# A change to a kernel

A Trainium2 kernel in Tile. Each change is traced through the code before it is run; then its result is given, and at the end why.

## The inputs

From the reference program:

~~~python
kernel_name = 'mk_adaln_d1_jaxref_r4_a8c630'
_drawn_inputs = setup_inputs
def setup_inputs(seed: int=0):
    np.random.seed(seed)
    _w = jnp.asarray
    def _L0_attn_setup():
        import jax, jax.numpy as jnp
        import numpy as np
        B, S, DIM = (2, 512, 256)
        H, DH = (16, 64)
        WIN = 128
        key = jax.random.key(seed)
        k1, k2, k3 = jax.random.split(key, 3)
        x = jax.random.normal(k1, (B, S, DIM), dtype=jnp.float32)
        Wqkv = jax.random.normal(k2, (DIM, 3 * H * DH), dtype=jnp.float32) * DIM ** (-0.5)
        Wout = jax.random.normal(k3, (H * DH, DIM), dtype=jnp.float32) * (H * DH) ** (-0.5)
        return {'x': x, 'Wqkv': Wqkv, 'Wout': Wout}
    _L0_attn_in = _L0_attn_setup()
    def _L0_ffn_setup():
        import math
        import jax, jax.numpy as jnp
        import numpy as np
        B, L, D, FF, E, K = (4, 512, 256, 1024, 8, 2)
        CAPACITY_FACTOR = 1.25
        T = B * L
        CAP = math.ceil(CAPACITY_FACTOR * T * K / E)
        key = jax.random.key(seed)
        ks = jax.random.split(key, 7)
        return {'h': jax.random.normal(ks[0], (B, L, D), dtype=jnp.float32), 'gate_w': 0.02 * jax.random.normal(ks[1], (E, D), dtype=jnp.float32), 'gate_b': jnp.zeros((E,), dtype=jnp.float32), 'W1': 0.02 * jax.random.normal(ks[2], (E, D, FF), dtype=jnp.float32), 'b1': jnp.zeros((E, FF), dtype=jnp.float32), 'W2': 0.02 * jax.random.normal(ks[3], (E, FF, D), dtype=jnp.float32), 'b2': jnp.zeros((E, D), dtype=jnp.float32)}
    _L0_ffn_in = _L0_ffn_setup()
    _L0_c = _w((lambda *s: np.random.randn(*s).astype(np.float32) * 0.05)(2, 256))
    _L0_wmod = _w((lambda *s: np.random.randn(*s).astype(np.float32) * 0.05)(256, 6 * 256) * 256 ** (-0.5))
    _d = {'L0_attn_x': _L0_attn_in['x'], 'L0_attn_Wqkv': _L0_attn_in['Wqkv'], 'L0_attn_Wout': _L0_attn_in['Wout'], 'L0_ffn_gate_w': _L0_ffn_in['gate_w'], 'L0_ffn_gate_b': _L0_ffn_in['gate_b'], 'L0_ffn_W1': _L0_ffn_in['W1'], 'L0_ffn_b1': _L0_ffn_in['b1'], 'L0_ffn_W2': _L0_ffn_in['W2'], 'L0_ffn_b2': _L0_ffn_in['b2'], 'L0_c': _L0_c, 'L0_wmod': _L0_wmod}
    _x0 = _d['L0_attn_x']
    _d['L0_attn_x'] = jax.random.normal(jax.random.fold_in(jax.random.key(seed), 1), (2, 2048, 256), dtype=_x0.dtype)
    del _x0
    return _d
def setup_inputs(seed=0):
    import zlib
    import numpy as np
    out = dict(_drawn_inputs(seed))
    spreads = {'L0_ffn_gate_b': (0.0, 0.8), 'L0_ffn_b1': (0.0, 0.8), 'L0_ffn_b2': (0.0, 0.8)}
    factors = {'L0_ffn_gate_w': 5.811, 'L0_ffn_W1': 7.522, 'L0_ffn_W2': 6.024}
    for name, (base, spread) in spreads.items():
        noise = np.random.default_rng([zlib.crc32(name.encode()), seed]).standard_normal(out[name].shape)
        drawn = base * np.exp(spread * noise) if base else spread * noise
        out[name] = jnp.asarray(drawn.astype(out[name].dtype))
    for name, factor in factors.items():
        out[name] = (out[name] * factor).astype(out[name].dtype)
    return out
~~~

## The kernel

This version passes the check below. Parts that the changes do not touch are left out, as marked.

~~~python
from contextlib import ExitStack
import concourse.bass as bass
import concourse.tile as tile
from concourse import mybir
from concourse._compat import with_exitstack
from concourse.masks import make_identity
FP = mybir.dt.float32
FR = mybir.dt.float32r
I32 = mybir.dt.int32
AF = mybir.ActivationFunctionType
ALU = mybir.AluOpType
AX = mybir.AxisListType
PSUM = bass.MemoryType.PSUM
DRAM = bass.MemoryType.DRAM
P = 128
EPS = 1e-5
MASKED = -1e30
LOG_TINY = -87.33654
BIG = 3.0e38
@with_exitstack
def adaln_block_kernel(
    ctx: ExitStack,
# ... lines 23 to 35 left out
):
    nc = tc.nc
    B, S, D = x.shape
    DH = 64
    H = wqkv.shape[1] // 3 // DH
    HD = H * DH
    E, _, FF = w1.shape
    CAP = 640
    KC = 2
    BUF = KC * CAP
    NSLOT = E * BUF
    T = B * S
    NT = T // P
    ND = D // P
    NP = H // 2
    NF = FF // P
    NB = BUF // P
    SBT = 2
    NG = NT // SBT
    GPB = S // P // SBT
    TS = SBT * P
    EARLY = (4 * P, 4 * P)
    WIDE = 6
    QSCALE = DH ** -0.5
    ROW = D + 2 + B * E
    TOK = D
    WGT = D + 2
    xf = x.rearrange("b s d -> (b s) d")
    of = out.rearrange("b s d -> (b s) d")
    dram = ctx.enter_context(tc.tile_pool(name="dram", bufs=1, space=DRAM))
    xbuf = dram.tile([NSLOT, ROW], FP, name="xbuf", tag="xbuf")
    const = ctx.enter_context(tc.tile_pool(name="const", bufs=1))
    bigw = ctx.enter_context(tc.tile_pool(name="bigw", bufs=1))
    stage = ctx.enter_context(tc.tile_pool(name="stage", bufs=2))
    ring = {}
    def bank(name, shape=(P, 512)):
        return ring["pool"].tile(list(shape), FP, tag="ring", name=name, bufs=ring["bufs"])
    ident = const.tile([P, P], FP, name="ident")
    gbr = const.tile([P, B, D], FP, name="gbr")
    rowd = dram.tile([B, 4, D], FP, name="rowd", tag="rowd")
    b1T = const.tile([P, E * NF], FP, name="b1T")
    tri = const.tile([P, P], FP, name="tri")
    ones = const.tile([P, P], FP, name="ones")
    gwT = const.tile([P, ND, E], FP, name="gwT")
    gbias = const.tile([P, E], FP, name="gbias")
    rev = const.tile([P, E], FP, name="rev")
    pref = const.tile([P, NT + 1, KC, E], FP, name="pref")
    tokid = const.tile([P, NT], I32, name="tokid")
    shift = const.tile([P, 2], FP, name="shift")
    fill = const.tile([P, E], I32, name="fill")
    eps = const.tile([P, SBT], FP, name="eps")
    mhalf = const.tile([P, SBT], FP, name="mhalf")
    xp = ctx.enter_context(tc.tile_pool(name="xp", bufs=3))
    cl = ctx.enter_context(tc.tile_pool(name="close", bufs=2))
    small = ctx.enter_context(tc.tile_pool(name="small", bufs=3))
    rows = {}
    def load_rows(b):
        rows["at"] = cl.tile([P, 3, D], FP, tag="rows", name=f"rows_{b}", bufs=1)
        nc.sync.dma_start(
            out=rows["at"].rearrange("p i d -> p (i d)"),
            in_=rowd[b : b + 1, 0:3, :].rearrange("a i d -> a (i d)").to_broadcast([P, 3 * D]),
        )
    def load(src, shape, name, pool=stage, tag="raw"):
        raw = pool.tile(shape, FP, tag=tag, name=f"raw_{name}")
        nc.sync.dma_start(out=raw, in_=src)
        return raw
    def upper(hi, raw, scale=None):
        return nc.scalar.copy(hi, raw) if scale is None else nc.scalar.mul(hi, raw, scale)
    def lower(hi, lo, raw, scale=None, eng=nc.vector):
        if scale is None:
            return eng.tensor_tensor(lo, raw, hi, ALU.subtract)
        return eng.scalar_tensor_tensor(lo, raw, scale, hi, ALU.mult, ALU.subtract)
    def split(hi, lo, raw):
        return upper(hi, raw), lower(hi, lo, raw)
    class Expert:
        def __init__(self, e):
            self.e, self.w, self.raws, self.pieces = e, None, {}, self.steps()
        def parts(self):
            if self.w is None:
                tag = ("big", "odd")[self.e % 2]
                self.w = bigw.tile(
                    [P, 2, ND * FF + NF * D], FR, tag=tag, name=f"we_{self.e}", bufs=1
                )
            return (
                self.w[:, :, 0 : ND * FF].rearrange("p a (k f) -> p a k f", k=ND),
                self.w[:, :, ND * FF :].rearrange("p a (k d) -> p a k d", k=NF),
            )
        def get(self, i):
            e, s = self.e, slice(i % 2 * FF // 2, (i % 2 + 1) * FF // 2)
            if i < 2:
                src, shape = w1[e, :, s].rearrange("(k p) f -> p k f", p=P), [P, ND, FF // 2]
            else:
                src, shape = w2[e, s, :].rearrange("(k p) d -> p k d", p=P), [P, NF // 2, D]
            self.raws[i] = load(src, shape, f"w_{e}_{i}")
        def use(self, i, eng):
            wa, wb = self.parts()
            if i < 2:
                s = slice(i * FF // 2, (i + 1) * FF // 2)
                hi, lo = wa[:, 0, :, s], wa[:, 1, :, s]
            else:
                s = slice((i - 2) * NF // 2, (i - 1) * NF // 2)
                hi, lo = wb[:, 0, s, :], wb[:, 1, s, :]
            raw = self.raws.pop(i)
            parts = upper(hi, raw), lower(hi, lo, raw, eng=eng)
            for part in parts:
                if self.e > 1:
                    tc.keep_in_program_order(part)
        def steps(self):
            for i in range(2):
                self.get(i)
            yield
            for i in range(4):
                self.use(i, nc.gpsimd if self.e == 1 else nc.vector)
                if i < 2:
                    self.get(i + 2)
                yield
    attn = ExitStack()
    aw = attn.enter_context(tc.tile_pool(name="attn_w", bufs=1))
    wq = bigw.tile([P, 2, ND, 3 * HD], FR, tag="big", name="wq")
    wo = aw.tile([P, 2, NP, D], FR, name="wo")
    after = aw.tile([P, P], FP, name="after")
    within = aw.tile([P, P], I32, name="within")
    kr = bigw.tile([P, 2, NP, 2 * SBT, P], FR, tag="odd", name="kr")
    cols = aw.tile([P, 2, ND, B], FP, name="cols")
    def load_x(g):
        xg = xp.tile([P, SBT, D], FP, tag="x", name=f"x_{g}")
        nc.sync.dma_start(
            out=xg, in_=xf[g * TS : (g + 1) * TS, :].rearrange("(t p) d -> p t d", p=P)
        )
        return xg
    wk = attn.enter_context(tc.tile_pool(name="work", bufs=2, reuse_waits="tile"))
    wl = attn.enter_context(tc.tile_pool(name="work_late", bufs=2, reuse_waits="tile"))
    psa = attn.enter_context(tc.tile_pool(name="psa", bufs=2, space=PSUM, reuse_waits="tile"))
    ring.update(pool=psa, bufs=6)
    def norm_stats(src, name):
        mv = small.tile([P, SBT, 2], FP, tag="mv", name=f"mv_{name}")
        for t in range(SBT):
            st = small.tile([P, 6], FP, tag="st", name=f"st_{name}_{t}")
            nc.vector.bn_stats(st, src[:, t, :])
            nc.vector.bn_aggr(mv[:, t, :], st)
        ve = small.tile([P, SBT], FP, tag="ve", name=f"ve_{name}")
        nc.gpsimd.tensor_tensor(ve, mv[:, :, 1], eps, ALU.add)
        rs = small.tile([P, SBT], FP, tag="rs", name=f"rs_{name}")
        nc.gpsimd.tensor_tensor(rs, ve, mhalf, ALU.pow)
        return mv, rs
    def passes(out_, pairs, start=True, stop=True, **kw):
        last = len(pairs) - 1
        for n, ((ah, al), (bh, bl)) in enumerate(pairs):
            for i, (a, b) in enumerate(((ah, bh), (ah, bl), (al, bh))):
                nc.tensor.matmul(
                    out=out_, lhsT=a, rhs=b,
                    start=start and n == 0 and i == 0,
                    stop=stop and n == last and i == 2, **kw,
                )
    qs, vs, xs, hs = {}, {}, {}, {}
    def keep_warm(n):
        tp = bank("idle")
        for i in range(n):
            nc.tensor.transpose(tp[:, i % 4 * P : (i % 4 + 1) * P], ident, ident)
    def norm(g):
        b = g // GPB
        xg = xs[g]
        mv, rs = norm_stats(xg, f"a{g}")
        yield
        z = wk.tile([P, SBT, D], FP, tag="t2", name=f"z_{g}")
        for t in range(SBT):
# ... lines 202 to 204 left out
            )
        yield
        tp = bank(f"tp_h{g}")
        for k in range(ND):
            for t in range(SBT):
                nc.tensor.transpose(
                    tp[:, k * TS + t * P : k * TS + (t + 1) * P], z[:, t, k * P : (k + 1) * P], ident
                )
        yield
        hT = wk.tile([P, ND, TS], FP, tag="t2", name=f"hT_{g}")
        if g == 0:
# ... lines 216 to 221 left out
        hh = wk.tile([P, ND, TS], FR, tag="hh", name=f"hh_{g}")
        hl = wk.tile([P, ND, TS], FR, tag="hl", name=f"hl_{g}")
        if g:
            yield
            nc.scalar.copy(hh, hT)
            yield
        else:
            for k in range(ND):
                nc.scalar.copy(hh[:, k, :], hT[:, k, :])
            yield
        nc.vector.tensor_tensor(hl, hT, hh, ALU.subtract)
        hs[g] = (hh, hl)
        yield
    def project_qk(g, p2, i):
        hh, hl = hs[g]
# ... lines 237 to 247 left out
        if i == 0:
            qh = wk.tile([P, 2, TS], FR, tag="qh", name=f"qh_{g}_{p2}", bufs=3)
            ql = wk.tile([P, 2, TS], FR, tag="ql", name=f"ql_{g}_{p2}", bufs=3)
# ... lines 251 to 256 left out
    def part(dh, dl, src):
        nc.scalar.copy(dh, src)
        nc.vector.tensor_tensor(dl, src, dh, ALU.subtract)
    def project_v(g, t, hf):
# ... lines 261 to 273 left out
        v = wl.tile([P, 512], FP, tag=f"v{t}{hf}", name=f"v_{g}_{t}_{hf}", bufs=1 + (t or hf))
# ... lines 275 to 281 left out
    order.__enter__()
    first = norm(0)
    start = ExitStack()
    sp = start.enter_context(tc.tile_pool(name="setup", bufs=1))
    cr = sp.tile([B * ND, P], FP, name="cr")
# ... lines 287 to 289 left out
    def load_mod(m):
        wms[m] = sp.tile([P, ND, 2 * D], FP, tag="wm", name=f"wm_{m}")
        nc.sync.dma_start(
            out=wms[m],
            in_=wmod.rearrange("(k p) f -> p k f", p=P)[:, :, 2 * m * D : (2 * m + 2) * D],
        )
    load_mod(0)
    def columns(n):
        i, j = divmod(n, 3)
        return slice(j * HD + i * HD // 2, j * HD + (i + 1) * HD // 2)
    def weights(n):
        raw = load(
            wqkv[:, columns(n)].rearrange("(k p) f -> p k f", p=P), [P, ND, HD // 2], f"wq{n}",
            *((sp, "wm") if n == 2 else ()),
        )
        hi, lo = (wq[:, m, :, columns(n)] for m in range(2))
        scale = None if n % 3 else QSCALE
        yield
        upper(hi, raw, scale)
        yield
        lower(hi, lo, raw, scale)
    def weights_out(i):
        s = slice(i * NP // 2, (i + 1) * NP // 2)
        raw = load(
            wout[i * HD // 2 : (i + 1) * HD // 2, :].rearrange("(k p) d -> p k d", p=P),
            [P, NP // 2, D], f"wo{i}",
        )
        hi, lo = (wo[:, m, s, :] for m in range(2))
        yield
        upper(hi, raw)
        yield
        lower(hi, lo, raw, eng=nc.gpsimd)
    parts_ = [weights(n) for n in range(6)] + [weights_out(i) for i in range(2)]
    def high(n):
        next(parts_[n])
    def low(n):
        next(parts_[n], None)
        if n != 2 and n < 6:
            next(parts_[n + (3 if n < 2 else 2)])
    for n in range(2):
        next(parts_[n])
    xs[1] = load_x(1)
    gw = sp.tile([E, D], FP, name="gw")
    nc.sync.dma_start(out=gw, in_=gate_w)
    b1r = sp.tile([E * NF, P], FP, name="b1r")
# ... lines 335 to 344 left out
    zero = sp.tile([P, P], FP, name="zero")
# ... lines 346 to 350 left out
    wf = sp.tile([P, P], FP, name="wf")
# ... lines 352 to 356 left out
    irev = sp.tile([P, E], I32, name="irev")
# ... lines 358 to 363 left out
    sg = sp.tile([B * ND, P], FP, name="sg")
    nc.scalar.activation(sg, cr, AF.Exp, scale=-1.0)
    nc.vector.tensor_scalar(sg, sg, 1.0, None, ALU.add)
    nc.vector.reciprocal(sg, sg)
    nc.vector.tensor_tensor(sg, sg, cr, ALU.mult)
    next(first)
    keep_warm(13)
    tp = bank("tp_c")
    nc.tensor.transpose(tp[:, 0 : B * ND], sg, ident[0 : B * ND, 0 : B * ND])
    scT = sp.tile([P, B, ND], FP, name="scT")
    nc.vector.tensor_copy(scT.rearrange("p b k -> p (b k)"), tp[:, 0 : B * ND])
    blank = sp.tile([P, ROW], FP, name="blank")
    nc.gpsimd.memset(blank, 0.0)
    nc.gpsimd.memset(blank[:, TOK : TOK + 1].bitcast(I32), 2 * T)
    def modulation(m):
        mr = bank(f"mod_{m}")
        for k in range(ND):
            nc.tensor.matmul(
                out=mr[0:B, :], lhsT=scT[:, :, k], rhs=wms[m][:, k, :],
                start=(k == 0), stop=(k == ND - 1),
            )
        return mr
    keep_warm(6)
    mr = modulation(0)
    next(parts_[2])
    wide2 = sp.tile([B, 2, D], FP, tag="wide", name="wide_0").rearrange("b i d -> b (i d)")
    next(first)
    nc.vector.tensor_copy(wide2, mr[0:B, :])
    next(first)
    keep_warm(4)
    mc = bank("mod_cols")
# ... lines 395 to 399 left out
    nc.vector.tensor_scalar(
        colf[:, ND * B : 2 * ND * B], mc[:, ND * B : 2 * ND * B], 1.0, None, ALU.add
    )
    nc.vector.tensor_copy(colf[:, 0 : ND * B], mc[:, 0 : ND * B])
    high(0)
    next(first)
    low(0)
    next(first)
    high(1)
    low(1)
# ... lines 410 to 413 left out
    sgn = sp.tile([B, D], FP, name="sgn")
    mag = sp.tile([B, D], FP, name="mag")
    def second_half():
        for n in range(3, 8):
# ... lines 418 to 420 left out
            high(n)
            yield
            low(n)
            yield
        tp = bank("tp_g")
        for k in range(ND):
# ... lines 427 to 433 left out
        nc.vector.tensor_copy(b1T, tp[:, ND * E : ND * E + E * NF])
        yield
        for g in range(2):
            mr = modulation(g + 1)
            if g == 0:
                load_mod(2)
            wide = sp.tile([B, 2, D], FP, tag="wide", name=f"wide_{g + 1}")
            gate, plain = (mr[0:B, 0:D], mr[0:B, D:]) if g == 0 else (mr[0:B, D:], mr[0:B, 0:D])
            nc.vector.tensor_scalar(sgn, gate, 0.0, 2.0, ALU.is_ge, ALU.mult)
            nc.vector.tensor_scalar(sgn, sgn, -1.0, None, ALU.add)
            nc.vector.tensor_tensor(mag, gate, sgn, ALU.mult)
            nc.vector.scalar_tensor_tensor(
# ... lines 446 to 449 left out
            else:
                nc.vector.tensor_scalar(wide[:, 0, :], plain, 1.0, None, ALU.add)
            nc.sync.dma_start(out=rowd[:, 2 * g : 2 * g + 2, :], in_=wide)
            yield
        load_rows(0)
        for b in range(B):
            nc.sync.dma_start(out=gbr[:, b, :], in_=rowd[b, 3:4, :].to_broadcast([P, D]))
    def clear(i):
        nc.sync.dma_start(
            out=xbuf[i * CAP : (i + 1) * CAP, :].rearrange("(p n) d -> p n d", p=P),
            in_=blank.rearrange("p (a d) -> p a d", a=1).to_broadcast([P, CAP // P, ROW]),
        )
    def key_blocks(g, t):
        own = (g % 2) * SBT + t
        before = (own - 1) % (2 * SBT)
        if before < own:
            return slice(before, own + 1), 0
        return slice(own, before + 1, before - own), 1
    scs, pms, mxs, dens, pTs, avs = {}, {}, {}, {}, {}, {}
    def scores(g, hp):
        first = g % GPB == 0
        qh, ql = (a[:, hp % 2, :] for a in qs[g, hp // 2])
        sc = [bank(f"sc_{g}_{hp}_{h}", (P, SBT, 2 * P)) for h in range(2)]
        for t in range(SBT):
            blk, bef = key_blocks(g, t)
            lo = P if first and t == 0 else 0
            if lo:
                blk = slice(blk.start, blk.start + 1) if bef else slice(blk.stop - 1, blk.stop)
# ... lines 478 to 488 left out
    def pack(g, hp):
        sc = scs.pop((g, hp))
        pm = wk.tile([P, 2, SBT, P], FP, tag="pm", name=f"pm_{g}_{hp}", bufs=4)
        first = g % GPB == 0
        late = []
        for h in range(2):
            blocks = sc[h].rearrange("p t (n k) -> p (t n) k", n=2)
            if first:
                ts, own, before = slice(1, 2), slice(3, 4), slice(2, 3)
            elif key_blocks(g, 0)[1]:
# ... lines 499 to 503 left out
            late.append((h, ts, n, blocks[:, before, :]))
            if first:
                blocks = sc[1 - h].rearrange("p t (n k) -> p (t n) k", n=2)
                nc.vector.tensor_tensor(pm[:, 1 - h, 0, :], blocks[:, 1, :], after, ALU.add)
# ... lines 508 to 514 left out
    def maximum(g, hp):
        mx = small.tile([P, 2, SBT], FP, tag="mx", name=f"mx_{g}_{hp}")
        nc.vector.tensor_reduce(
            mx.rearrange("p h t -> p (h t)"), pms[g, hp].rearrange("p h t k -> p (h t) k"), AX.X,
            ALU.max, negate=True,
        )
        mxs[g, hp] = mx
    def exps(g, hp, tiles):
        pm, mx = pms[g, hp], mxs[g, hp]
        if (g, hp) not in dens:
            dens[g, hp] = small.tile([P, 2, SBT], FP, tag="den", name=f"den_{g}_{hp}", bufs=4)
        den = dens[g, hp]
        for i in tiles:
            h, t = divmod(i, SBT)
            nc.scalar.activation(
                pm[:, h, t, :], pm[:, h, t, :], AF.Exp, bias=mx[:, h, t : t + 1],
                accum_out=den[:, h, t : t + 1],
            )
    def normalize(g, hp):
        pm, den = pms[g, hp], dens.pop((g, hp))
        rd = small.tile([P, 2, SBT], FP, tag="rd", name=f"rd_{g}_{hp}")
        nc.vector.reciprocal(rd, den)
        pmv = pm.rearrange("p h t k -> p (h t) k")
        nc.gpsimd.tensor_tensor(
            pmv, pmv,
            rd.rearrange("p h (t a) -> p (h t) a", a=1).to_broadcast([P, 2 * SBT, P]),
            ALU.mult,
        )
    tps = {}
    def turn(g, hp):
        pm = pms.pop((g, hp))
        tp = bank(f"tp_{g}_{hp}", (P, 2, SBT, P))
        for h in range(2):
            for t in range(SBT):
                nc.tensor.transpose(tp[:, h, t, :], pm[:, h, t, :], ident)
        tps[g, hp] = tp
    def unpack(g, hp):
        t0 = 1 if g % GPB == 0 else 0
        n = SBT - t0
        pT = wl.tile([P, 2, SBT, 2, P], FP, tag="pT", name=f"pT_{g}_{hp}")
# ... lines 555 to 565 left out
    def values(g, hp):
# ... lines 567 to 582 left out
        ah = wl.tile([P, TS], FR, tag="ah", name=f"ah_{nm}")
        al = wl.tile([P, TS], FR, tag="al", name=f"al_{nm}")
# ... lines 585 to 588 left out
    def out_project(g, hp):
        ah, al = avs.pop((g, hp))
        if hp == 0:
            pos[g] = psa.tile([P, SBT, D], FP, tag="po", name=f"po_{g}")
        for t in range(SBT):
            s = slice(t * P, (t + 1) * P)
            passes(
                pos[g][:, t, :],
                [((ah[:, s], al[:, s]), (wo[:, 0, hp, :], wo[:, 1, hp, :]))],
                start=(hp == 0 and t == 0), stop=(hp == NP - 1), skip_group_check=True,
            )
    def close(g):
        b = g // GPB
        j0 = g * SBT
        late = g >= NG - 3
        adder = nc.vector if g >= NG - 2 else nc.gpsimd
        po, xg = pos.pop(g), xs.pop(g)
        def wide2(a):
            return a.rearrange("p (t d) -> p t d", t=1).to_broadcast([P, SBT, D])
        h2 = cl.tile([P, SBT, ROW], FP, tag="h2", name=f"h2_{g}")
# ... lines 609 to 613 left out
        )
        yield
        mv, rs = norm_stats(xg, f"f{g}")
        yield
        for t in range(SBT):
            nc.vector.tensor_scalar(
# ... lines 620 to 628 left out
        )
        if g % GPB == GPB - 1 and b + 1 < B:
            load_rows(b + 1)
        yield
        tp = bank(f"tp_f{g}")
        for t in range(SBT):
# ... lines 635 to 637 left out
        h2T = cl.tile([P, SBT * ND, P], FP, tag="h2T", name=f"h2T_{g}", bufs=1)
        nc.scalar.copy(h2T.rearrange("p o t -> p (o t)"), tp)
        yield
        pl = bank(f"pl_{g}")
        for t in range(SBT):
# ... lines 643 to 647 left out
        lg = small.tile([P, SBT, E], FP, tag="lg", name=f"lg_{g}")
# ... lines 649 to 652 left out
        def tile3(name):
            return small.tile([P, SBT, E], FP, tag=name, name=f"{name}_{g}", bufs=2)
        def tile2(name, n=SBT):
            return small.tile([P, n], FP, tag=name, name=f"{name}_{g}", bufs=2)
        def wide(a):
            return a.rearrange("p (t a) -> p t a", a=1).to_broadcast([P, SBT, E])
# ... lines 659 to 662 left out
        nc.vector.tensor_tensor(d, lg, wide(top), ALU.subtract)
        nc.vector.tensor_scalar(d, d, LOG_TINY, None, ALU.max)
        yield
        ex = tile3("ex")
        nc.scalar.activation(ex, d, AF.Exp)
        oh = small.tile([P, SBT, KC, E], FP, tag="oh", name=f"oh_{g}")
        pick = small.tile([P, SBT, KC], FP, tag="pick", name=f"pick_{g}")
        for k in range(KC):
# ... lines 671 to 674 left out
            nc.vector.tensor_tensor(cand, cand, revb, ALU.mult)
            first = tile2("first")
            nc.vector.tensor_reduce(first, cand, AX.X, ALU.max)
            nc.vector.tensor_copy(pick[:, :, k], first)
            nc.vector.tensor_tensor(oh[:, :, k, :], revb, wide(first), ALU.is_equal)
            if k + 1 < KC:
                gone = tile3("gone")
                nc.vector.tensor_scalar(gone, oh[:, :, k, :], MASKED, None, ALU.mult)
                nc.vector.tensor_tensor(d, d, gone, ALU.add)
                yield
        for t in range(SBT):
            nc.vector.tensor_tensor(
                pref[:, j0 + t + 1, :, :], pref[:, j0 + t, :, :], oh[:, t, :, :], ALU.add
            )
        yield
        cnt = bank(f"cnt_{g}")
        n = SBT * KC * E
        ohf = oh.rearrange("p t k e -> p (t k e)")
        def totals(j, name):
            tot = bank(f"tot_{name}")
            nc.tensor.matmul(
                out=tot[:, 0 : KC * E], lhsT=ones,
                rhs=pref[:, j, :, :].rearrange("p k e -> p (k e)"), start=True, stop=True,
            )
            both = small.tile([P, KC, E], FP, tag="both", name=f"both_{name}", bufs=2)
            nc.vector.tensor_scalar(
                both.rearrange("p k e -> p (k e)"), tot[:, 0 : KC * E], float(CAP), None, ALU.min
            )
            total = small.tile([P, E], FP, tag="total", name=f"total_{name}", bufs=2)
            nc.vector.tensor_tensor(total, both[:, 0, :], both[:, 1, :], ALU.add)
            return total
        nc.tensor.matmul(out=cnt[:, 0:n], lhsT=tri, rhs=ohf, start=True, stop=False)
        nc.tensor.matmul(
            out=cnt[:, 0:n], lhsT=ones,
            rhs=pref[:, j0 : j0 + SBT, :, :].rearrange("p t k e -> p (t k e)"),
            start=False, stop=True,
        )
        counts = small.tile([P, n], FP, tag="counts", name=f"counts_{g}", bufs=2)
        nc.vector.tensor_copy(counts, cnt[:, 0:n])
        if g in (NG - 3, NG - 1):
            e = 0 if g < NG - 1 else 1
            total = totals(j0, g)
            nc.vector.tensor_scalar(
                shift[:, e : e + 1], total[:, e : e + 1], -1.0, float(EARLY[e]), ALU.mult, ALU.add
            )
            nc.vector.tensor_scalar(shift[:, e : e + 1], shift[:, e : e + 1], 0.0, None, ALU.max)
        yield
        sm = tile2("sm")
        nc.vector.tensor_reduce(sm, ex, AX.X, ALU.add)
        rsm = tile2("rsm")
        nc.vector.reciprocal(rsm, sm)
        wt = tile3("wt")
        nc.vector.tensor_tensor(wt, oh[:, :, 0, :], oh[:, :, 1, :], ALU.add)
        nc.vector.tensor_tensor(wt, wt, ex, ALU.mult)
        nc.vector.tensor_tensor(h2[:, :, WGT + b * E : WGT + (b + 1) * E], wt, wide(rsm), ALU.mult)
        yield
        pk = pick.rearrange("p t k -> p (t k)")
        def own(counts, name):
            mine = small.tile([P, SBT, KC, E], FP, tag="mine", name=f"{name}_mine_{g}", bufs=2)
            nc.vector.tensor_tensor(mine, counts, oh, ALU.mult)
            r = tile2(name, SBT * KC)
            nc.vector.tensor_reduce(r, mine.rearrange("p t k e -> p (t k) e"), AX.X, ALU.add)
            return r
        kept = small.tile([P, SBT, KC, E], FP, tag="kept", name=f"kept_{g}", bufs=2)
        nc.vector.tensor_scalar(
            kept.rearrange("p t k e -> p (t k e)"), counts, float(CAP), None, ALU.min
        )
        both = tile3("all")
        nc.vector.tensor_tensor(both, kept[:, :, 0, :], kept[:, :, 1, :], ALU.add)
        pos_ = own(
            both.rearrange("p t (a e) -> p t a e", a=1).to_broadcast([P, SBT, KC, E]), "pos"
        )
        rank = own(counts.rearrange("p (t k e) -> p t k e", t=SBT, k=KC), "rank")
        yield
        over = tile2("over", SBT * KC)
        nc.vector.tensor_scalar(over, rank, float(CAP), float(2 * NSLOT), ALU.is_ge, ALU.mult)
        rows_of = NSLOT
        if late:
            rows_of = NSLOT - EARLY[0]
            for e in range(1 if g < NG - 1 else 2):
                sel = tile2("sel", SBT * KC)
                nc.vector.tensor_scalar(
                    sel, pk, float((E - e) * P), shift[:, e : e + 1], ALU.is_equal, ALU.mult
                )
                nc.vector.tensor_tensor(pos_, pos_, sel, ALU.add)
        slot = tile2("slot", SBT * KC)
        nc.vector.scalar_tensor_tensor(slot, pk, float(NB), pos_, ALU.mult, ALU.subtract)
        sslot = small.tile([P, SBT * KC], I32, tag="sslot", name=f"sslot_{g}")
        nc.vector.scalar_tensor_tensor(sslot, over, -1.0, slot, ALU.add, ALU.add)
        for t in range(SBT):
            for k in range(KC):
                put = nc.gpsimd.indirect_dma_start(
                    out=xbuf[0:rows_of, :],
                    out_offset=bass.IndirectOffsetOnAxis(
                        ap=sslot[:, t * KC + k : t * KC + k + 1], axis=0
                    ),
                    in_=h2[:, t, :],
                    in_offset=None,
                    bounds_check=rows_of - 1,
                    oob_is_err=False,
                ).ins
                for other in placed:
                    tc.declare_no_dep(put, other, reason="different rows")
                placed.append(put)
        if g == NG - 1:
            total = totals(NT, "all")
            nc.vector.tensor_tensor(total[:, 0:2], total[:, 0:2], shift, ALU.add)
            nc.vector.tensor_copy(fill, total)
    LAG = 2
    items = []
    for e in range(E):
        head = 2 if e < 2 else 4 if e == E - 1 else WIDE
        ends = [0, *range(4, NB + 1, 2)] if e == 1 else [0, *range(head, NB + 1, 2)]
        items += [(e, range(lo, hi)) for lo, hi in zip(ends, ends[1:])]
    NI = len(items)
    xts, xTs, hms, yps, b2s = {}, {}, {}, {}, {}
    def narrow(q):
        return q > NI - NB // 2 + 1
    def load_b2(e):
        pool = mp if e else const
        b2s[e] = pool.tile([P, D], FP, tag="b2", name=f"b2_{e}")
        nc.sync.dma_start(out=b2s[e], in_=b2[e : e + 1, :].to_broadcast([P, D]))
    def load_slots(q, more=0):
        e, tiles = items[q]
        hi = items[q + more][1].stop
        m = hi - tiles.start
        if q < 2:
            xt = (cl if q else early).tile([P, m, ROW], FP, tag="xt", name=f"xt_{q}", bufs=1)
        else:
            w = WIDE if m > 4 or not more else 4
            xt = mp.tile([P, w, ROW], FP, tag=f"xt{w}", name=f"xt_{q}", bufs=1 if w == 4 else 3)
        r0 = (E - e) * BUF - hi * P
        nc.sync.dma_start(
            out=xt[:, 0:m, :], in_=xbuf[r0 : r0 + m * P, :].rearrange("(n p) d -> p n d", p=P)
        )
        for i in range(q, q + more + 1):
            t = items[i][1]
            xts[i] = xt[:, hi - t.stop : hi - t.start, :]
    def turn_slots(q, n0):
        tiles = items[q][1]
        if n0 == 0:
            w = len(tiles)
            if q and (w > 2 or q == 6 or items[q - 1][0] == E - 1 and items[q - 1][1].start == 0):
                w = WIDE
            xTs[q] = [
                xp.tile([P, ND, w * P], FR, tag="x", name=f"xT{i}_{q}") if q == 1 else
                (mp if q else early).tile([P, ND, w * P], FR, tag=f"xT{i}{w}", name=f"xT{i}_{q}")
                for i in range(2)
            ]
        m = min(2, len(tiles) - n0)
        if m <= 0:
            return
        tp = bank(f"tp_x{q}_{n0}")
        tpv = tp.rearrange("p (d s) -> p d s", d=ND)
        for n in range(m):
            for d in range(ND):
                turned = nc.tensor.transpose(
                    tpv[:, d, n * P : (n + 1) * P], xts[q][:, n0 + n, d * P : (d + 1) * P], ident
                )
                if q > 6:
                    tc.keep_in_program_order(turned)
        s = slice(n0 * P, (n0 + m) * P)
        split(xTs[q][0][:, :, s], xTs[q][1][:, :, s], tpv[:, :, 0 : m * P])
    def first_layer(q, f):
        e, tiles = items[q]
        wa = experts[e].parts()[0]
        xh, xl = xTs[q]
        bias = b1T[:, e * NF + f : e * NF + f + 1]
        W = len(tiles) * P
        pool, w, bufs = (mp, WIDE * P, 1) if q else (early, W, 1)
        per = w // W
        if f % per == 0:
            first_layer.at = [
                pool.tile([P, w], FR, tag=f"hm{i}", name=f"hm{i}_{q}_{f}", bufs=2 + bufs)
# ... lines 849 to 874 left out
        hms[q, f] = (hh, hl)
    def second_layer(q, f, only=None):
        e, tiles = items[q]
        wb = experts[e].parts()[1]
        hh, hl = hms[q, f]
        two = 1 if narrow(q) else 2
        if q not in yps:
            if q:
                yps[q] = [
                    pm_.tile([P, 2, D], FP, tag=f"y{i}", name=f"y{i}_{q}")
                    for i in range((len(tiles) + two - 1) // two)
                ]
            else:
                yps[q] = [psa.tile([P, 2, D], FP, tag="po", name="y0")]
        for n in range(len(tiles)):
            if only is not None and n != only:
                continue
            s = slice(n * P, (n + 1) * P)
            passes(
                yps[q][n // two][:, n % two, :],
                [((hh[:, s], hl[:, s]), (wb[:, 0, f, :], wb[:, 1, f, :]))],
                start=(f == 0 and n % two == 0), stop=(f == NF - 1), skip_group_check=True,
            )
    scales = {}
    def scale_of(q, n):
        o = WGT + items[q][0]
        pool = mp if q else early
        gw_ = pool.tile([P, D], FP, tag="gw", name=f"gw_{q}_{n}", bufs=6 if q else 2)
        wt = [xts[q][:, n, o + b * E : o + b * E + 1] for b in range(B)]
        scaled = nc.scalar.mul(gw_, gbr[:, 0, :], wt[0])
        if q not in (0, 1, 5):
            tc.keep_in_program_order(scaled)
        nc.vector.scalar_tensor_tensor(gw_, gbr[:, 1, :], wt[1], gw_, ALU.mult, ALU.add)
        tok = pool.tile([P, 1], I32, tag="tok", name=f"tok_{q}_{n}", bufs=7 if q else 2)
        nc.gpsimd.tensor_copy(tok, xts[q][:, n, TOK : TOK + 1].bitcast(I32))
        return gw_, tok
    given = {}
    ready = []
    def results(q, n0, m):
        e = items[q][0]
        two = 1 if narrow(q) else 2
        if q:
            ys = mp.tile([P, 2, D], FP, tag="ys", name=f"ys_{q}_{n0}", bufs=4)
        else:
            ys = early.tile([P, 2, D], FP, tag="ys", name=f"ys_{q}_{n0}")
        nc.vector.tensor_tensor(
            ys[:, 0:m, :], yps[q][n0 // two][:, 0:m, :],
            b2s[e].rearrange("p (a d) -> p a d", a=1).to_broadcast([P, m, D]), ALU.add,
        )
        ready.extend((q, n0 + i, ys[:, i, :]) for i in range(m))
    def give():
        for q, n, y in ready:
            gw_, tok = scales.pop((q, n))
            (nc.vector if items[q][0] == E - 1 else nc.gpsimd).tensor_tensor(y, y, gw_, ALU.mult)
            add = nc.gpsimd.indirect_dma_start(
                out=of,
                out_offset=bass.IndirectOffsetOnAxis(
                    ap=tok[:, 0:1], axis=0
                ),
                in_=y,
                in_offset=None,
                bounds_check=T - 1,
                oob_is_err=False,
                compute_op=ALU.add,
            )
            ins = add.ins
            for other in given.get(q, ()):
                tc.declare_no_dep(ins, other, reason="different rows")
            given.setdefault(q, []).append(ins)
        ready.clear()
    NU = NG * NP
    NW = NU // 2
    VALUES = [[(0, 0)], [(1, 0)], [(0, 1)], [(1, 1)]]
    LAST_VALUES = [[(0, 0), (1, 0)], [(0, 1)], [], []]
    NORM = ["0B", "1A", "1H", "1H", "2A", "2B"]
    CLOSE = ["0H", "1A", "1B", "2H", "3H", "4A", "4B", "5H", "6A", "6B", "6C"]
    LATE = {
        NG - 3: "0H 1A 1B 1V 2A 2B 2V 3A 3B 3C 3M".split(),
        NG - 2: [],
        NG - 1: [],
    }
    SECOND = "0B 0M 0M 0C 1B 1S 1V 2H 3H 3V 4A 4A 5A 5A".split()
    places, closes = {}, {}
    def place(work, w, at):
        for a in at:
            places.setdefault((w + int(a[0]), a[1]), []).append(work)
    for g in range(NG):
        if g:
            place(norm(g), (g - 1) * (NP // 2), NORM)
        closes[g] = close(g)
        place(closes[g], g * (NP // 2) + 6, LATE.get(g, CLOSE))
    def layers(q):
        for f in range(NF + LAG):
            if f < NF:
                first_layer(q, f)
            if f >= LAG:
                second_layer(q, f - LAG)
            n = f - 8 + 2 * q if q < 2 else f
            if 0 <= n < len(items[q][1]):
                scales[q, n] = scale_of(q, n)
            yield
        for n0 in range(0, len(items[q][1]), 2):
            results(q, n0, 2)
    experts = {e: Expert(e) for e in range(2)}
    place(experts[0].pieces, NW - 4, ["0A"])
    def go(w, at):
        for work in places.pop((w, at), ()):
            next(work, None)
    def pair(w):
        return [divmod(u, NP) for u in (2 * w, 2 * w + 1)] if 0 <= w < NW else [None, None]
    def iteration(w):
        g, p2 = divmod(w, NP // 2)
        if p2 == NP // 2 - 1 and g and g + 2 < NG:
            xs[g + 2] = load_x(g + 2)
        for i in range(2 * w - 2, 2 * w):
            if 0 <= i < E * KC:
                clear(i)
        new, old, turned, done = pair(w), pair(w - 1), pair(w - 2), pair(w - 3)
        ahead = [divmod(i, NP // 2) for i in range(w + 1, NW if w == NW - 3 else w + 2)]
        if turned[0]:
            turn(*turned[0])
            unpack(*turned[0])
        if old[0]:
            normalize(*old[0])
        go(w, "A")
        q = [project_qk(*a, 0) for a in ahead[:1]]
        if old[1]:
            exps(*old[1], [0])
        for a in q:
            part(*a)
        if turned[1]:
            turn(*turned[1])
        if old[1]:
            exps(*old[1], [1, 2])
        if turned[1]:
            unpack(*turned[1])
        if old[1]:
            exps(*old[1], [3])
        go(w, "B")
        k = [project_qk(*a, 1) for a in ahead[:1]]
        if old[1]:
            normalize(*old[1])
        for a in k:
            part(*a)
        for a in ahead[1:]:
            for i in range(2):
                part(*project_qk(*a, i))
        if done[0]:
            out_project(*done[0])
        if True:
            for a in VALUES[p2] if g + 1 < NG else LAST_VALUES[p2]:
                project_v(g, *a)
        go(w, "M")
# ... lines 1028 to 1050 left out
    for w in range(NW - 2):
        if w == E * KC // 2 + 1:
            start.close()
            early = attn.enter_context(tc.tile_pool(name="early", bufs=1, reuse_waits="tile"))
        iteration(w)
    before, early_on, A, C, Z = pair(NW - 5), pair(NW - 4), pair(NW - 3), pair(NW - 2), pair(NW - 1)
    G = NG - 1
    first = layers(0)
    def use(e):
        next(experts[e].pieces, None)
    def out(g):
        next(closes[g], None)
    load_b2(0)
    load_slots(0)
    load_slots(1)
    project_v(G, 1, 1)
    turn(*early_on[0])
# ... lines 1068 to 1073 left out
    normalize(*A[1])
    for u in before:
        out_project(*u)
    scores(*C[0])
    pack(*C[0])
    maximum(*C[0])
    scores(*C[1])
    pack(*C[1])
    maximum(*C[1])
    exps(*C[0], [0, 1, 2, 3])
    use(0)
    values(*early_on[0])
    values(*early_on[1])
    turn(*A[0])
    unpack(*A[0])
    turn(*A[1])
    unpack(*A[1])
    normalize(*C[0])
    exps(*C[1], [0, 1, 2, 3])
    out(NG - 2)
    scores(*Z[0])
    pack(*Z[0])
    maximum(*Z[0])
    scores(*Z[1])
    pack(*Z[1])
    maximum(*Z[1])
    normalize(*C[1])
    for u in early_on:
        out_project(*u)
    use(0)
    values(*A[0])
    values(*A[1])
    exps(*Z[0], [0, 1, 2, 3])
    turn(*C[0])
    unpack(*C[0])
    normalize(*Z[0])
    turn_slots(0, 0)
    out(NG - 2)
    turn(*C[1])
    unpack(*C[1])
    exps(*Z[1], [0, 1, 2, 3])
    normalize(*Z[1])
    for u in A:
        out_project(*u)
    use(0)
    out(NG - 2)
    values(*C[0])
    values(*C[1])
    next(first)
    turn(*Z[0])
    unpack(*Z[0])
    out(NG - 2)
    next(first)
    turn(*Z[1])
    unpack(*Z[1])
    out(NG - 2)
    use(0)
    out(NG - 2)
    use(1)
    next(first)
    for u in C:
        out_project(*u)
    out(NG - 2)
    next(first)
    values(*Z[0])
    values(*Z[1])
    use(1)
    out(NG - 2)
    next(first)
    out(NG - 2)
    out(NG - 2)
    next(first)
    for u in Z:
        out_project(*u)
    out(NG - 2)
    use(1)
    out(G)
    next(first)
    out(G)
    next(first)
    turn_slots(1, 0)
    next(first)
    next(first)
    out(G)
    use(1)
    next(first, None)
    give()
    attn.close()
    mp = ctx.enter_context(tc.tile_pool(name="moe", bufs=2, reuse_waits="tile"))
    pm_ = ctx.enter_context(tc.tile_pool(name="pmoe", bufs=1, space=PSUM, reuse_waits="tile"))
    ring.update(pool=pm_, bufs=5)
    load_slots(5)
    load_b2(1)
    second = layers(1)
    for f in range(NF + LAG + 1):
        next(second, None)
        if f in (0, 1, 2, 4, 6, 7, 8):
            out(G)
        if f == 3:
            use(1)
        if f in (5, 7):
            turn_slots(5, f - 5)
    third = layers(5)
    for f in range(NF + LAG + 1):
        next(third, None)
        if f == 1:
            out(G)
            load_slots(2, 2)
            load_slots(6, 2)
        if f == 0:
            give()
        if f == 7:
            turn_slots(2, 0)
    order.__exit__(None, None, None)
    def item(q, steps):
        m = len(items[q][1])
        for f in range(NF + (0 if narrow(q) else LAG)):
            if f < NF:
                first_layer(q, f)
            for step in steps.get(f, ()):
                step()
            if f >= LAG and not narrow(q):
                second_layer(q, f - LAG)
            n = f - 1 if q > 1 else f - 5
            if 0 <= n < m:
                scales[q, n] = scale_of(q, n)
        if narrow(q):
            for n in range(m):
                for f in range(NF):
                    second_layer(q, f, n)
                results(q, n, 1)
                give()
        else:
            for n0 in range(0, m, 2):
                results(q, n0, min(2, m - n0))
            give()
    def do(f, *a):
        return lambda: f(*a)
    def start_expert(e):
        if e < E and e not in experts:
            experts[e] = Expert(e)
            load_b2(e)
    def piece(e):
        start_expert(e)
        if e < E:
            next(experts[e].pieces, None)
    def fills():
        _, v = nc.values_load_multi_w_load_instructions(
            fill[0:1, 0:E], min_val=0, max_val=BUF
        )
        filled.extend(v)
    def further(q):
        e, tiles = items[q]
        with tc.If(filled[e] > tiles.start * P):
            more = q + 1 < NI and items[q + 1][0] == e
            item(q, {3: [do(turn_slots, q + 1, 0)]} if more else {})
            if more:
                further(q + 1)
    filled = []
    PIECES = (0, 2, 3, 4, 6)
    item(
        2,
        {
            0: [give],
            1: [do(load_slots, 9), do(piece, 2)],
            2: [fills],
            3: [do(turn_slots, 6, 0)],
            7: [do(turn_slots, 3, 0)],
        },
    )
    further(3)
    more = {f: [do(piece, 2)] for f in (0, 1, 4, 5)}
    more[7] = [do(turn_slots, 7, 0)]
    for i in range(3):
        more.setdefault(2 + 2 * i, []).append(do(turn_slots, 9, 2 * i))
    item(6, more)
    further(7)
    heads = [q for q in range(9, NI) if items[q][1].start == 0]
    for q, q2 in zip(heads, heads[1:] + [NI]):
        e = items[q][0]
        more = {f: [do(piece, e + 1)] for f in PIECES}
        more[0].insert(0, do(load_slots, q + 1, q2 - q - 2))
        more.setdefault(7, []).append(do(turn_slots, q + 1, 0))
        if q2 < NI:
            more.setdefault(1, []).append(do(load_slots, q2))
            for i in range(3):
                more.setdefault(4 + i, []).append(do(turn_slots, q2, 2 * i))
        item(q, more)
        further(q + 1)
_INS = [
    "L0_attn_x", "L0_attn_Wqkv", "L0_attn_Wout", "L0_ffn_gate_w", "L0_ffn_gate_b", "L0_ffn_W1",
    "L0_ffn_b1", "L0_ffn_W2", "L0_ffn_b2", "L0_c", "L0_wmod",
]
def kernel(**inputs):
    import numpy as _np
    import concourse.bacc as _bacc
    from concourse.bass_utils import run_bass_kernel_spmd as _run
    nc = _bacc.Bacc("TRN2", target_bir_lowering=False, num_devices=1)
    arrays, args = {}, []
    for name in _INS:
        a = _np.ascontiguousarray(inputs[name])
        arrays[f"in_{name}_dram"] = a
        args.append(
            nc.dram_tensor(f"in_{name}_dram", a.shape, mybir.dt.from_np(a.dtype), kind="ExternalInput").ap()
        )
    shape = arrays["in_L0_attn_x_dram"].shape
    args.append(nc.dram_tensor("out_0_dram", shape, FP, kind="ExternalOutput").ap())
    with tile.TileContext(nc, schedule_with_timeline_sim=True) as tc:
        adaln_block_kernel(tc, *args)
    r = _run(nc, [arrays], core_ids=[0])
    return r.results[0]["out_0_dram"]
~~~

## The check

Each version is built for the chip and then run in the instruction-level simulator with its race detector on. The run must end, and the outputs must be finite and agree with the reference within bounds. A version can fail by a data race, a semaphore race, a deadlock, NaN or inf, wrong values, a read of memory that it has not written, or a refusal by the build. The simulator fills memory that was never written with NaN and refuses most reads of bytes that still belong to an earlier tile. Tile gives a tile its slot at its first write; tiles of one tag take their slots in the order in which the code first writes them, while other ready work may be reordered; a deadlock over slots is found when the kernel is built.

## Change 1, to the kernel above

~~~diff
--- before.py
+++ after.py
@@ -762,6 +762,7 @@
         sslot = small.tile([P, SBT * KC], I32, tag="sslot", name=f"sslot_{g}")
         nc.vector.scalar_tensor_tensor(sslot, over, -1.0, slot, ALU.add, ALU.add)
         for t in range(SBT):
+            yield
             for k in range(KC):
                 put = nc.gpsimd.indirect_dma_start(
                     out=xbuf[0:rows_of, :],
@@ -947,9 +948,9 @@
     VALUES = [[(0, 0)], [(1, 0)], [(0, 1)], [(1, 1)]]
     LAST_VALUES = [[(0, 0), (1, 0)], [(0, 1)], [], []]
     NORM = ["0B", "1A", "1H", "1H", "2A", "2B"]
-    CLOSE = ["0H", "1A", "1B", "2H", "3H", "4A", "4B", "5H", "6A", "6B", "6C"]
+    CLOSE = ["0H", "1A", "1B", "2H", "3H", "4A", "4B", "5H", "6A", "6B", "6C", "6C", "6C"]
     LATE = {
-        NG - 3: "0H 1A 1B 1V 2A 2B 2V 3A 3B 3C 3M".split(),
+        NG - 3: "0H 1A 1B 1V 2A 2B 2V 3A 3B 3C 3C 3C 3M".split(),
         NG - 2: [],
         NG - 1: [],
     }
@@ -1146,15 +1147,17 @@
     for u in Z:
         out_project(*u)
     out(NG - 2)
+    out(NG - 2)
+    out(G)
+    next(first)
+    out(G)
+    out(NG - 2)
+    next(first)
+    turn_slots(1, 0)
     use(1)
     out(G)
     next(first)
-    out(G)
-    next(first)
-    turn_slots(1, 0)
-    next(first)
-    next(first)
-    out(G)
+    next(first)
     use(1)
     next(first, None)
     give()
@@ -1162,6 +1165,14 @@
     mp = ctx.enter_context(tc.tile_pool(name="moe", bufs=2, reuse_waits="tile"))
     pm_ = ctx.enter_context(tc.tile_pool(name="pmoe", bufs=1, space=PSUM, reuse_waits="tile"))
     ring.update(pool=pm_, bufs=5)
+    def start_expert(e):
+        if e < E and e not in experts:
+            experts[e] = Expert(e)
+            load_b2(e)
+    def piece(e):
+        start_expert(e)
+        if e < E:
+            next(experts[e].pieces, None)
     load_slots(5)
     load_b2(1)
     second = layers(1)
@@ -1169,19 +1180,22 @@
         next(second, None)
         if f in (0, 1, 2, 4, 6, 7, 8):
             out(G)
-        if f == 3:
+        if f == 4:
             use(1)
         if f in (5, 7):
             turn_slots(5, f - 5)
     third = layers(5)
     for f in range(NF + LAG + 1):
         next(third, None)
+        if f < 2:
+            out(G)
         if f == 1:
             out(G)
             load_slots(2, 2)
             load_slots(6, 2)
         if f == 0:
             give()
+            piece(2)
         if f == 7:
             turn_slots(2, 0)
     order.__exit__(None, None, None)
@@ -1209,14 +1223,6 @@
             give()
     def do(f, *a):
         return lambda: f(*a)
-    def start_expert(e):
-        if e < E and e not in experts:
-            experts[e] = Expert(e)
-            load_b2(e)
-    def piece(e):
-        start_expert(e)
-        if e < E:
-            next(experts[e].pieces, None)
     def fills():
         _, v = nc.values_load_multi_w_load_instructions(
             fill[0:1, 0:E], min_val=0, max_val=BUF
@@ -1235,7 +1241,7 @@
         2,
         {
             0: [give],
-            1: [do(load_slots, 9), do(piece, 2)],
+            1: [do(load_slots, 9)],
             2: [fills],
             3: [do(turn_slots, 6, 0)],
             7: [do(turn_slots, 3, 0)],
~~~

### Trace

1. The hunks, in order.
 - `close`: a `yield` at the head of each `t` trip of the scatter loop. It touches `sslot`, `h2` and `xbuf` by timing only.
 - `CLOSE` and `LATE[NG - 3]`: two more `C` entries each.
 - Tail after `out_project(*u)` for `Z`: `out(NG - 2)`, `out(G)`, `next(first)`, `turn_slots(1, 0)` and `use(1)` are reordered, and two `out(NG - 2)` are added.
 - `start_expert` and `piece` are defined earlier, after `mp` and `pm_`.
 - Second loop: `use(1)` moves from `f == 3` to `f == 4`.
 - Third loop: `out(G)` for `f < 2`, and `piece(2)` at `f == 0`. Tags `raw` and `b2` are touched.
 - The old definitions are removed, and `do(piece, 2)` is dropped from item 2.

2. Sizes: T = 4096, NT = 32, SBT = 2, NG = 16, G = 15, NP = 8, NU = 128, NW = 64, NB = 10, BUF = 1280, NSLOT = 10240. The items of expert 0 are q 0..4 and those of expert 1 are q 5..8.

3. How many advances does `close` need? The printed yields before the scatter follow the `h2` sum, `norm_stats`, `load_rows`, the `h2T` copy, `d` clamped, the k = 0 pick, `pref`, `counts`, the weights, and `rank`. That is 10, hence 11 segments, and the old `CLOSE` had 11 entries. Parts of `close` are left out, but the agreement with 11 indicates no hidden yield. Two trips add two yields, giving 13 segments: 11 makes `sslot`, 12 scatters t = 0, 13 scatters t = 1.

4. Do the lists supply 13? `CLOSE` has 11 + 2 = 13. `LATE[13]` has 0H, 1A, 1B, 1V, 2A, 2B, 2V, 3A, 3B, 3C, 3C, 3C, 3M = 13. `place` appends one entry per letter, and `go` calls `next` for each entry, so three equal entries advance three times. Group 0 ends at w = 12, group 7 at w = 28+12 = 40, group 12 at w = 48+12 = 60. Group 13 ends at w = 52+6+3 = 61. The loop is `range(NW - 2)`, whose last trip is w = 61. Whether `M` or `C` runs first within a trip changes only which segment lands where, not the total. The `C` call sits in the partly left-out `iteration`, but the old lists also used it, at 6C and 3C.

5. Group 14 by hand. Calls to `out(NG - 2)`: after `exps(*C[1])`, after `turn_slots(0, 0)`, after `use(0)` following A, after Z[0] unpack, after Z[1] unpack, after `use(0)`, after C's projection, after `use(1)` following Z's values, then one and two more, making 10. After Z's projection come 11 and 12, and 13 follows the second `out(G)`. The lines left out near the start of the tail cannot be counted, but the visible old total of 11 matches the old segments. Every scatter of group 14 therefore precedes `load_slots(5)`.

6. Group 15. The tail gives `out(G)` three times, before `attn.close()`. The second loop gives seven (f = 0, 1, 2, 4, 6, 7, 8), total 10. The third loop gives 11 at f = 0, 12 at f = 1 from `if f < 2`, then 13 from `if f == 1`. Only after that come `load_slots(2, 2)` and `load_slots(6, 2)`. `fill` is written in segment 13, before `fills` reads it at item 2, step 2. A short count would have left expert rows blank; there is none.

7. Does a bank call cross the pool change? Segments 1 to 3 of `close` print no `bank`; `tp_f` opens segment 4. Before and after the change exactly three segments of group 15 run before `ring.update(pool=pm_, bufs=5)`. Segment 13 calls `totals(NT, "all")` on `pm_`, at f = 1 as before. The bank order is unchanged there.

8. Can a scatter now meet a load of the same rows? Loads 0 and 1 read rows 9984..10239 and 9728..9983. Groups 13 to 15 scatter into `xbuf[0:rows_of]` with `rows_of` = 10240 − 512 = 9728, so these do not overlap. Load 5 reads rows 8960 − 512 = 8448..8959. Group 14's writes are earlier in program order and group 15's later, so Tile draws both edges; `declare_no_dep` covers only the pairs in `placed`. Group 15 also adds `shift[:, 1:2]` to expert 1's positions, which keeps it off those rows. Splitting the t loop leaves the RAW and WAR edges in place.

9. `h2` lives longer: does `bufs=2` hold? Group g's last scatter is at w = 4g+12; group g+1 starts at 4g+10 and g+2 at 4g+14, so two are live. In the tail h2_15 is written in G's segment 1 while h2_14 still waits for segments 12 and 13. h2_13 ended at w = 61, so its slot serves h2_15, and its release depends on nothing later. `sslot` has three buffers and only consecutive groups overlap. Between segments 11 and 13 of group 14, G's segments 1 and 2 write mv, st, ve, rs and h2 tiles, none of which segment 12 or 13 reads. No slot cycle results.

10. `shift` and `pref`: group 14 reads `shift[:, 0:1]` in segment 11, and group 15 writes `shift[:, 1:2]` in its segment 8, later. G's `pref` update comes in its segment 7, long after group 14's.

11. `first` and `turn_slots(1, 0)`. After Z the old code had four `next(first)` and a final `next(first, None)`; the new one has one, one, two, then the final one. The transposes come after two in both. `xT0_1` and `xT1_1` take tag `x` of `xp` with three slots. x_13 and x_14 are finished with, because group 14 is past its norm; x_15 keeps the third slot for G's segment 3. The split precedes `layers(1)`, which reads it.

12. Expert 1 pieces: five steps. `use(1)` is called after `use(0)`, after Z's values, after `turn_slots(1, 0)`, before the last `next(first, None)`, then at f = 4: five. The last writes `wb` rows 4..7 before `third = layers(5)` starts. The `second` loop uses expert 0 only, so f = 4 is early enough.

13. Expert 2 pieces: one at third f = 0, then four in item 6 (f = 0, 1, 4, 5), five in all. The first only loads raws 2_0 and 2_1 into `stage`, two slots of tag `raw`; their previous holders are w_1_2 and w_1_3, consumed by the fourth and fifth `use(1)`, both earlier in program order. The sync queue thus waits only on work already issued. The `big` tile is first written by item 6's piece, after `further(3)` finishes expert 0. `load_b2(2)` takes the second `b2` slot of `mp`, beside b2_1; b2_3 comes at q = 9, after expert 1.

14. Names: `piece` uses `experts`, `Expert`, `load_b2` and `mp`, all bound before its first call. `E` is 8. Later `do(piece, ...)` calls find the moved function. No operand, shape or pool size changes.

15. Weighing. Every `close` generator's count balances at 13, every moved load stays after its writers, and slot reuse never waits on later work. The riskiest new access is group 15's scatters, both at third f = 1, just before `load_slots(2, 2)`; the line `if f < 2:` with the `out(G)` retained at `f == 1` closes it. The remaining doubt is the left-out lines of `iteration` and `close`. A pass is expected.

Verdict before the run: it passes the check (chance of passing: 88 in 100).

### Result

The version passed the check.

## Why change 1 passed

A near version read memory that it had not written, or went out of bounds:

~~~text
RuntimeError: Attempt to read data for sbuf tensor we_1_12129 (id: 1806) accessed memory that's potentially conflicting with
  - kr_98 (line 158, id: 24)
~~~

From that version to this one:

~~~diff
--- before.py
+++ after.py
@@ -1159,4 +1159,5 @@
     next(first)
     next(first)
+    use(1)
     next(first, None)
     give()
@@ -1165,4 +1166,12 @@
     pm_ = ctx.enter_context(tc.tile_pool(name="pmoe", bufs=1, space=PSUM, reuse_waits="tile"))
     ring.update(pool=pm_, bufs=5)
+    def start_expert(e):
+        if e < E and e not in experts:
+            experts[e] = Expert(e)
+            load_b2(e)
+    def piece(e):
+        start_expert(e)
+        if e < E:
+            next(experts[e].pieces, None)
     load_slots(5)
     load_b2(1)
@@ -1172,5 +1181,5 @@
         if f in (0, 1, 2, 4, 6, 7, 8):
             out(G)
-        if f == 2:
+        if f == 4:
             use(1)
         if f in (5, 7):
@@ -1187,4 +1196,5 @@
         if f == 0:
             give()
+            piece(2)
         if f == 7:
             turn_slots(2, 0)
@@ -1214,12 +1224,4 @@
     def do(f, *a):
         return lambda: f(*a)
-    def start_expert(e):
-        if e < E and e not in experts:
-            experts[e] = Expert(e)
-            load_b2(e)
-    def piece(e):
-        start_expert(e)
-        if e < E:
-            next(experts[e].pieces, None)
     def fills():
         _, v = nc.values_load_multi_w_load_instructions(
@@ -1240,5 +1242,5 @@
         {
             0: [give],
-            1: [do(load_slots, 9), do(piece, 2)],
+            1: [do(load_slots, 9)],
             2: [fills],
             3: [do(turn_slots, 6, 0)],
~~~

It could most easily have broken in the expert-1 weights. `steps()` has five steps: a load of raws 0 and 1, then four `self.use(i, ...)`, the last of which writes `wb[:, a, 4:8, :]`. No other printed line advances them before `third = layers(5)`, whose items belong to expert 1. This version calls `use(1)` five times: after `use(0)`, after Z's `values`, after `turn_slots(1, 0)`, before `next(first, None)`, and at `if f == 4:`.

The near version lacks the `use(1)` before `next(first, None)`, and its loop call stands at `if f == 2:`, so it makes four. Nothing later replaces the missing step, because `piece` is called only for expert 2 and up. Rows 4 to 7 of `wb` stay unwritten. `we_1` and `kr` share tag "odd" with `bufs=1`, so `second_layer` reads bytes still holding `kr`. The message names these two tensors but no rows or reading instruction; those are likely, from the count.

The rule, in the code and the check's statement: for most reads, a tile part must be written before it is read. The other risk, the scatter's two new yields, is closed because `close` needs 13 advances and the lists, the tail and the added `if f < 2:` supply 13.

The trace in hindsight. Step 12 decided it: five `use(1)` calls for five steps, the last before `layers(5)` starts, which is the count the near version misses.

One false tally, in step 5: "then one and two more, making 10". The eight named calls are followed by two more, giving the stated 10; the later 11, 12 and 13 hold. Step 9 is also false where it says that `h2_14` still waits for segments 12 and 13 when G's segment 1 writes `h2_15`: the tail issues segment 12 before the first `out(G)`, so only segment 13 is left, and the conclusion on the two slots holds.

Steps 3 to 5 rested on partly left-out lines: `close`, `iteration` and the start of the tail. The result is consistent with 13 segments and settles that doubt for this run. Step 15 ranked the group-15 scatters riskiest, while the near version failed at the weights of step 12. Behaviour on a chip: not run.

To carry over. When a change moves hand-placed `next` or `use` calls on a generator that loads a tile in pieces, count the calls against its steps, and check that the call for each piece precedes the first reader of that piece, since a missing call raises no error by itself here.
